# A change to a kernel

A Trainium2 kernel in Tile for eight cores. Each change is traced through the code before it is run; then its result is given, and at the end why.

## The inputs

From the reference program:

~~~python
kernel_name = 'mk_seq_preln_d1_jaxref_r4_cb5bee'
~~~

The reference program's inputs, by name, type and shape, before any split over the cores:

~~~text
L0_attn_x: bfloat16 [16, 1024, 256]
L0_attn_W_ret: bfloat16 [256, 256]
L0_attn_b_ret: bfloat16 [256]
L0_attn_ln1_scale: bfloat16 [256]
L0_attn_ln1_bias: bfloat16 [256]
L0_attn_W1: bfloat16 [256, 1024]
L0_attn_b1: bfloat16 [1024]
L0_attn_W2: bfloat16 [1024, 256]
L0_attn_b2: bfloat16 [256]
L0_attn_ln2_scale: bfloat16 [256]
L0_attn_ln2_bias: bfloat16 [256]
L0_ffn_W_fc: bfloat16 [1024, 256]
L0_ffn_ln_w: bfloat16 [1024]
L0_ffn_ln_b: bfloat16 [1024]
L0_ffn_W_proj: bfloat16 [256, 1024]
~~~

## The kernel

This version passes the check below. Parts that the changes do not touch are left out, as marked.

~~~python
from concourse import bass, mybir
from concourse.libnrt import PhysicalAddress, get_dma_mask_from_physical, logical_to_physical_core_id
BF = mybir.dt.bfloat16
F32 = mybir.dt.float32
ACT = mybir.ActivationFunctionType
ALU = mybir.AluOpType
MESH = ("core_a", "core_b", "hbm")
# ... lines 8 to 30 stand in the diff
    return {"L0_attn_x": (MESH, None, None), "L0_ffn_W_fc": (MESH, None), "L0_ffn_W_proj": (None, MESH),
            "L0_ffn_ln_w": (MESH,)}
def phys_core(arm, rank):
    lg = arm.logical - arm.logical % 8 + rank
    return logical_to_physical_core_id(lg, arm.node_id_4, trn_type="TRN2")
def route(arm):
    rank = arm.logical % 8
    dst = phys_core(arm, 0)
    mask = get_dma_mask_from_physical(phys_core(arm, rank), dst)
    return rank, PhysicalAddress.from_phys(dst), mask
class Buf:
    def __init__(self, pool, name):
        self.pool, self.name, self.h, self.ops = pool, name, None, []
    def __getitem__(self, idx):
        return self.h[idx]
class Op:
    __slots__ = ("name", "alts", "fn", "preds", "succs", "bufs", "prio", "mode", "start", "end", "eng", "rank", "lag", "off", "delay", "idx", "at", "new")
class Program:
    SAME = {"PE": 0, "ACT": 125, "DVE": 125, "POOL": 80, "SP": 0, "DMA": 0, "RX": 0}
    def __init__(self):
        self.ops = []
        self.last = {}
        self.pools = {}
    def pool(self, name, n):
        self.pools[name] = n
    def buf(self, pool, name):
        return Buf(pool, name)
    def op(self, name, alts, fn, reads=(), writes=(), lag=None, delay=0, mode=None, after=(), off=0):
        o = Op()
        o.name, o.alts, o.fn, o.lag, o.off, o.delay, o.mode = name, alts, fn, lag, off, delay, mode
        o.preds, o.succs, o.bufs, o.start, o.idx = set(), set(), set(), None, len(self.ops)
        norm = lambda accs: [(a, None) if isinstance(a, Buf) else a for a in accs]
        for b, part in norm(reads):
            for (bb, pp), st in self.last.items():
                if bb is b and (part is None or pp is None or part == pp):
                    o.preds.update(st[0])
        for b, part in norm(writes):
            for (bb, pp), st in self.last.items():
                if bb is b and (part is None or pp is None or part == pp):
                    o.preds.update(st[0])
                    o.preds.update(st[1])
        for b, part in norm(reads):
            self.last.setdefault((b, part), [set(), set()])[1].add(o)
            o.bufs.add(b)
        for b, part in norm(writes):
            self.last[(b, part)] = [{o}, set()]
            o.bufs.add(b)
        o.preds.update(after)
        o.preds.discard(o)
        for p in o.preds:
            p.succs.add(o)
        for b in o.bufs:
            b.ops.append(o)
        self.ops.append(o)
        return o
    def lat(self, a, b):
        return self.SAME[a] if a == b else 180
    def schedule(self):
        for o in reversed(self.ops):
            o.rank = min(o.alts.values()) + max((s.rank + 150 for s in o.succs), default=0)
            o.prio = LAG[o.lag] + o.off - o.rank
        free = {e: 0 for e in self.SAME}
        slots = {p: [0] * n for p, n in self.pools.items()}
        left = {o: len(o.preds) for o in self.ops}
        uses = {b: len(b.ops) for o in self.ops for b in o.bufs}
        self.slot_of = {}
        table = "tanh"
        order, ready = [], []
        def arrive(o):
            o.at = [(max([p.end + self.lat(p.eng, e) for p in o.preds], default=0), e, dur) for e, dur in o.alts.items()]
            o.new = [b for b in o.bufs if b.pool is not None]
            ready.append(o)
        for o in self.ops:
            if not left[o]:
                arrive(o)
        while ready:
            cands = []
            for o in ready:
                t_slot = 0
                for b in o.new:
                    if b not in self.slot_of:
                        t = min((t for t in slots[b.pool] if t is not None), default=None)
                        if t is None:
# ... lines 114 to 124 stand in the diff
            s, _, _, o, e, dur = min((c for c in cands if c[4] == first[4] and c[0] <= limit), key=lambda c: (c[1], c[0], c[2]))
            o.start, o.eng = s, e
            table = o.mode or table
            free[e] = s + (dur * COLD if e == "PE" and s < COLD_UNTIL else dur)
            o.end = free[e] + o.delay
            for b in o.new:
                if b not in self.slot_of:
                    i = min((t, i) for i, t in enumerate(slots[b.pool]) if t is not None)[1]
                    slots[b.pool][i] = None
                    self.slot_of[b] = i
            for b in o.bufs:
                uses[b] -= 1
                if not uses[b] and b.pool is not None:
                    slots[b.pool][self.slot_of[b]] = max(x.end for x in b.ops) + 180
            order.append(o)
            ready.remove(o)
            for n in o.succs:
                left[n] -= 1
                if not left[n]:
                    arrive(n)
        assert len(order) == len(self.ops)
# ... lines 146 to 152 stand in the diff
    B = lambda pool, name: pr.buf(pool, name)
    V = lambda eng: {"DVE": K.nc.vector, "ACT": K.nc.scalar, "POOL": K.nc.gpsimd}[eng]
    MM = 0.513
    xg = [B(None, f"xg{g}") for g in range(4)]
    w = {n: B(None, n) for n in ("ra", "rb", "wret", "wl", "w1", "w2", "g2", "bl2", "va", "vb")}
    def load(name, buf, part, nbytes, fn, eng="DMA"):
        pr.op(name, {eng: max(720, nbytes / 330.0)}, lambda e, fn=fn: fn(), writes=[(buf, part)], delay=1600, lag="load",
              off=1e6 * len(pr.ops))
    for u in range(len(UNITS[0])):
        load(f"ldx0_{u}", xg[0], u, 262144 * UNITS[0][u] / 4, lambda u=u: K.load_x(0, u))
    pr.op("ldra", {"POOL": 2120}, lambda e: K.load_rows("ra"), writes=[w["ra"]], delay=2700, lag="load", off=1e6 * len(pr.ops))
    load("ldwret", w["wret"], None, 131072, lambda: K.load_w("wret"))
    load("ldwl", w["wl"], None, 131072 * 3, lambda: K.load_w("wl"))
    load("ldx1", xg[1], 0, 262144, lambda: K.load_x(1, 0))
    load("ldw1", w["w1"], None, 524288, lambda: K.load_w("w1"))
    load("ldrb", w["rb"], None, 3 * 720 * 330, lambda: K.load_rows("rb"))
    load("ldg2", w["g2"], None, 65536, lambda: K.load_bc("g2"))
    load("ldbl2", w["bl2"], None, 65536, lambda: K.load_bc("bl2"))
    load("ldx2", xg[2], 0, 262144, lambda: K.load_x(2, 0))
    load("ldw2", w["w2"], None, 524288, lambda: K.load_w("w2"))
    for u in range(len(UNITS[3])):
        load(f"ldx3_{u}", xg[3], u, 262144 * UNITS[3][u] / 4, lambda u=u: K.load_x(3, u))
    for n, rows in (("a", 8), ("b", 17)):
        vt = B("tr", "vt" + n)
        pr.op("vecsT" + n, {"PE": 60}, lambda e, n=n, vt=vt, rows=rows: K.nc.tensor.transpose(
            vt[:, 0:rows], K.rows[n][:, :], K.ident[0:rows, 0:rows]), reads=[w["r" + n]], writes=[vt], lag="load")
        pr.op("vecs" + n, {"DVE": 550 if n == "a" else 100}, lambda e, n=n, vt=vt: K.finish_vecs(n, vt),
              reads=[vt], writes=[w["v" + n]], lag="load")
    def stats(nm, src, parts, js, dst, lag):
        for j in js:
            st = B("st", f"st{nm}_{j}")
            pr.op(f"st{nm}_{j}", {"DVE": 335}, lambda e, st=st, j=j: K.nc.vector.bn_stats(st[:], src(j)),
                  reads=parts(j), writes=[st], lag=lag)
            pr.op(f"ag{nm}_{j}", {"DVE": 75}, lambda e, st=st, j=j: K.nc.vector.bn_aggr(dst[:, j, :], st[:]),
                  reads=[st], writes=[(dst, j)], lag=lag)
    def rstd(nm, mv, js, scale, eps, lag):
        ve, rs = B("ve", "ve" + nm), B("rs", "rs" + nm)
        j0, j1 = js[0], js[-1] + 1
        pr.op("ve" + nm, VE_ALT, lambda e: V(e).tensor_scalar(
            ve[:, j0:j1], mv[:, j0:j1, 1], eps, scale, op0=ALU.add, op1=ALU.mult), reads=[(mv, j) for j in js], writes=[ve], lag=lag)
        pr.op("rs" + nm, {"POOL": 345 + 160 * len(js)}, lambda e: K.nc.gpsimd.tensor_tensor(
            rs[:, j0:j1], ve[:, j0:j1], K.mhalf[:, j0:j1], op=ALU.pow), reads=[ve], writes=[rs], lag=lag)
        return rs
    def normalize(nm, dst, src, parts, wparts, js, mv, rs, lag, cost=256):
        for j in js:
# ... lines 198 to 204 stand in the diff
            pr.op("ng" + nm, {"DVE": 71}, lambda e: K.nc.vector.scalar_tensor_tensor(
                ng[:, j0:j1], mv[:, j0:j1, 0], -1.0, rs[:, j0:j1], op0=ALU.mult, op1=ALU.mult),
                reads=[*((mv, j) for j in js), rs], writes=[ng], lag=lag)
        def fn(e, j):
            if e == "ACT":
                K.nc.scalar.activation(dst(j), src(j), ACT.Identity, bias=ng[:, j:j + 1], scale=rs[:, j:j + 1])
# ... lines 211 to 222 stand in the diff
        for ui, nj in enumerate(UNITS[g]):
            nm = f"A{g}_{ui}"
            js = list(range(nj))
            N = 128 * nj
            xj = lambda j, g=g, j0=j0: K.xg[g][:, j0 + j, :]
            mv = B("mv", "mv" + nm)
# ... lines 229 to 235 stand in the diff
                    reads=[w["bl2"]], writes=[(xg[g], ui)], lag=lb, off=6000)
            ups = B("tr", "ups" + nm)
            for j in range(nj):
                def t_u(e, u=u, ups=ups, nj=nj, j=j):
                    pv = ups[:, 0:256 * nj].rearrange("p (k j q) -> p k j q", k=2, j=nj)
                    for k in range(2):
                        K.nc.tensor.transpose(pv[:, k, j, :], u[:, j, k * P:(k + 1) * P], K.ident[:])
                pr.op(f"tu{nm}_{j}", {"PE": 140}, t_u, reads=[(u, j)], writes=[(ups, j)], lag=la)
            uT = B("uT", "uT" + nm)
# ... lines 245 to 285 stand in the diff
                    pv = nps[:, 0:256 * nj].rearrange("p (k j q) -> p k j q", k=2, j=nj)
                    for k in range(2):
                        K.nc.tensor.transpose(pv[:, k, j, :], zn[:, j, k * P:(k + 1) * P], K.ident[:])
                pr.op(f"tn{nm}_{j}", {"PE": 140}, t_n, reads=[(zn, j)], writes=[(nps, j)], lag=lc)
            def h_of(e, g=g, nps=nps, nj=nj, N=N, j0=j0):
                for k in range(2):
                    K.nc.scalar.activation(hT[g][:, k, j0 * P:j0 * P + N], nps[:, k * N:(k + 1) * N], ACT.Identity,
                                           bias=K.hbias[:, k:k + 1], scale=K.vcol("L0_attn_ln1_scale", k))
            pr.op("h" + nm, {"ACT": 2 * (237 + .833 * N)}, h_of, reads=[nps, w["va"]], writes=[(hT[g], ui)], lag=lc)
            j0 += nj
    vT, x1 = {}, [B(None, f"x1_{g}") for g in range(4)]
    b1p = B(None, "b1p")
    def b1_fold():
        bp = B("tok", "b1ps")
        def fn(e):
            for m in range(8):
                for k in range(2):
                    K.nc.tensor.matmul(bp[:, m:m + 1], K.w1[:, k, m * P:(m + 1) * P], K.b2v[:, k:k + 1],
                                       start=(k == 0), stop=(k == 1))
        pr.op("b1mm", {"PE": 560}, fn, reads=[w["w1"], w["va"]], writes=[bp], lag="B0a")
        pr.op("b1p", {"DVE": 80}, lambda e: K.nc.vector.tensor_tensor(
            K.b1p[:], K.vecs8("L0_attn_b1"), bp[:, 0:8], op=ALU.subtract), reads=[bp, w["vb"]], writes=[b1p], lag="B0a")
    def stage_b(g):
        la, lb, lc = (f"B{g}{i}" for i in "abc")
        aT = B("aT", f"aT{g}")
        for m in range(8):
            ap = B("mm", f"ap{g}_{m}")
            def mm(e, ap=ap, m=m):
                for k in range(2):
                    K.nc.tensor.matmul(ap[:], K.w1[:, k, m * P:(m + 1) * P], hT[g][:, k, :], start=(k == 0), stop=(k == 1))
# ... lines 316 to 319 left out
        vT[g] = B("vT", f"vT{g}")
        mv, mv2 = B("mv", f"mvo{g}"), B("mv", f"mvx{g}")
        xj = lambda j: K.x1[g][:, j, :]
        for i in range(2):
            js = [2 * i, 2 * i + 1]
            sl = slice(2 * i, 2 * i + 2)
            fps = {}
            for j in js:
                fp = fps[j] = B("tok", f"fp{g}_{j}")
                def mm(e, fp=fp, j=j):
                    for m in range(8):
                        K.nc.tensor.matmul(fp[:, 0:256], aT[:, m, j * P:(j + 1) * P], K.w2[:, m, :], start=(m == 0), stop=(m == 7))
                        if m == 0:
                            for k in range(2):
                                K.nc.tensor.matmul(fp[:, k * P:(k + 1) * P], hT[g][:, k, j * P:(j + 1) * P], K.ident[:],
                                                   start=False, stop=False, skip_group_check=True)
                pr.op(f"fp{g}_{j}", {"PE": 8 * 256 * MM + 140}, mm, reads=[aT, w["w2"], hT[g]], writes=[fp], lag=lb)
                stats(f"o{g}", lambda j, fp=fp: fp[:, 0:256], lambda j, fp=fp: [fp], [j], mv, lb)
                if O_EVAC:
                    pr.op(f"oev{g}_{j}", {"ACT": 264}, lambda e, fp=fp, j=j: K.nc.scalar.copy(o[:, j, :], fp[:, 0:256]),
                          reads=[fp], writes=[(o, j)], lag=lb)
            rs = rstd(f"o{g}_{i}", mv, js, 1.0, EPS, lb)
            if O_EVAC:
                normalize(f"o{g}", lambda j: o[:, j, :], lambda j: o[:, j, :], lambda j: [(o, j)], lambda j: [(o, j)], js, mv, rs, lb)
# ... lines 344 to 352 stand in the diff
            rs2 = rstd(f"x{g}_{i}", mv2, js, 1.0, EPS, lc)
            normalize(f"v{g}", lambda j: v[:, j, :], xj, lambda j: [(x1[g], j)], lambda j: [(v, j)], js, mv2, rs2, lc)
            vps = B("tr", f"vps{g}_{i}")
            for j in js:
                def t_v(e, j=j, vps=vps):
                    pv = vps[:, 0:512].rearrange("p (k j q) -> p k j q", k=2, j=2)
                    for k in range(2):
                        K.nc.tensor.transpose(pv[:, k, j % 2, :], v[:, j, k * P:(k + 1) * P], K.ident[:])
                pr.op(f"tv{g}_{j}", {"PE": 140}, t_v, reads=[(v, j)], writes=[(vps, j)], lag=lc)
            pr.op(f"vT{g}_{i}", {"ACT": 478}, lambda e, i=i, vps=vps: K.nc.scalar.copy(
                vT[g][:, :, i * 256:(i + 1) * 256], vps[:, 0:512].rearrange("p (k n) -> p k n", k=2)),
                reads=[vps], writes=[(vT[g], i)], lag=lc)
            pr.op(f"xc{g}_{i}", {"POOL": 1107}, lambda e, sl=sl: K.nc.gpsimd.tensor_tensor(
                K.x1[g][:, sl, :], K.x1[g][:, sl, :], K.bcj("crow", 2), op=ALU.add),
                reads=[crow], writes=[(x1[g], j) for j in js], lag=lc, off=8000)
    G, wpc, crow = B(None, "G"), B(None, "wpc"), B(None, "crow")
    def prep():
        la, lb, lc = "P0", "P1", "P2"
# ... lines 371 to 373 left out
        for i in range(2):
            pr.op(f"abs{i}", {"ACT": 400}, lambda e, i=i: K.nc.scalar.activation(
                K.lt[:, i], K.wl[:, i], ACT.Abs, accum_out=K.sums[:, i:i + 1]), reads=[w["wl"]], writes=[(lt, i), (sums, i)], lag=la)
# ... lines 377 to 387 left out
            pr.op(f"gt{i}", {"DVE": 192}, lambda e, i=i: nv().tensor_scalar(
                K.gt[:, i], K.wl[:, i], K.thr[:, i:i + 1], None, op0=ALU.is_gt), reads=[thr, w["wl"]], writes=[(gt, i)], lag=lb)
            pr.op(f"lt{i}", {"DVE": 192}, lambda e, i=i: nv().tensor_scalar(
                K.lt[:, i], K.wl[:, i], K.thr[:, 2 + i:3 + i], None, op0=ALU.is_lt), reads=[thr, w["wl"]], writes=[(lt, i)], lag=lb)
# ... lines 392 to 402 left out
        pr.op("bcw", {"POOL": 300}, lambda e: K.bcast(1, K.G[:], K.mine[:]), reads=[mine], writes=[G], lag=lb, delay=10000)
        lnbb = B(None, "lnbb")
        pr.op("lnbb", {"POOL": 980}, lambda e: K.nc.gpsimd.tensor_copy(
            K.lnbb[:], K.vecs8("L0_ffn_ln_b").unsqueeze(2).to_broadcast([P, 8, P])), reads=[w["vb"]], writes=[lnbb], lag=lc)
        cp, kp, cb = B("tok", "cp"), B("tok", "kp"), B(None, "cb")
        def f_cp(e):
            for m in range(8):
                K.nc.tensor.matmul(cp[:, 0:256], K.avg[:], K.G[:, m, 512:768], start=(m == 0), stop=(m == 7))
        pr.op("cp", {"PE": 1100}, f_cp, reads=[G], writes=[cp], lag=lc)
        pr.op("cb", {"ACT": 358}, lambda e: K.nc.scalar.activation(K.cb[:], cp[:, 0:256], ACT.Identity, bias=K.dith[:]),
              reads=[cp], writes=[cb], lag=lc)
        def f_kp(e):
            for m in range(8):
                K.nc.tensor.matmul(kp[:, 0:256], K.lnbb[:, m, :], K.G[:, m, 256:512], start=(m == 0), stop=(m == 7))
        pr.op("kp", {"PE": 1100}, f_kp, reads=[G, lnbb], writes=[kp], lag=lc)
        pr.op("crow", {"ACT": 264}, lambda e: K.nc.scalar.copy(K.crow[:], kp[:, 0:256]), reads=[kp], writes=[crow], lag=lc)
        for hh in range(2):
            pr.op(f"wpc{hh}", {"POOL": 2050}, lambda e, hh=hh: K.nc.gpsimd.tensor_tensor(
                K.wpc[:, hh * 4:hh * 4 + 4, 0:256], K.G[:, hh * 4:hh * 4 + 4, 512:768],
                K.cb[:].unsqueeze(1).to_broadcast([P, 4, 256]), op=ALU.subtract), reads=[G, cb], writes=[(wpc, hh)], lag=lc)
    def square(e, dst, src):
        if e == "ACT":
            K.nc.scalar.activation(dst, src, ACT.Square)
# ... lines 426 to 432 stand in the diff
            def mm(e, pp=pp, m=m):
                for k in range(2):
                    K.nc.tensor.matmul(pp[:], K.G[:, m, k * P:(k + 1) * P], vT[g][:, k, :], start=(k == 0), stop=(k == 1))
            pr.op(f"pp{g}_{m}", {"PE": 1024 * MM}, mm, reads=[vT[g], G], writes=[pp], lag=la)
            pr.op(f"erf{g}_{m}", {"ACT": 478}, lambda e, pp=pp, m=m: K.nc.scalar.activation(pT[:, m, :], pp[:], ACT.Gelu),
                  reads=[pp], writes=[(pT, m)], lag=la, mode="erf")
            pr.op(f"sq{g}_{m}", SQ_ALT, lambda e, m=m: square(e, p2[:, m, :], pT[:, m, :]),
                  reads=[(pT, m)], writes=[(p2, m)], lag=la)
        j0 = 0
        for pi, nj in enumerate(PIECES[g]):
            for j in range(j0, j0 + nj):
                yp = B("tok", f"yp{g}_{j}")
                def mm(e, yp=yp, j=j):
                    for m in range(8):
                        K.nc.tensor.matmul(yp[:, 0:257], pT[:, m, j * P:(j + 1) * P], K.wpc[:, m, :], start=(m == 0), stop=(m == 7))
                    for m in range(8):
                        K.nc.tensor.matmul(yp[:, 257:258], p2[:, m, j * P:(j + 1) * P], K.onec[:], start=False,
# ... lines 450 to 476 stand in the diff
    stage_a(1)
    stage_a(2)
    stage_a(3)
    prep()
    for g in range(4):
        stage_b(g)
    for g in range(4):
        stage_c(g)
class Kernel:
    pass
def kernel(tc, ins, outs):
    nc = tc.nc
    out, x = outs[0], ins["L0_attn_x"]
    pr = Program()
    K = Kernel()
    K.nc = nc
    build(pr, K)
    order = pr.schedule()
    with (
# ... lines 496 to 502 stand in the diff
        for pn, n in pr.pools.items():
            for i in range(n):
                if pn in BANKS:
                    t = ps.tile([P, 1024] if pn == "tr" else [P, 512], BF if pn == "tr" else F32, name=f"{pn}{i}")
                else:
                    t = const.tile(shapes[pn], F32 if pn in ("st", "mv", "ve", "rs", "sm") else BF, name=f"{pn}{i}")
                handles[pn, i] = t
        for b, i in pr.slot_of.items():
            b.h = handles[b.pool, i]
        def C(name, shape, dt=BF):
            t = const.tile(shape, dt, name=name)
            setattr(K, name, t)
            return t
        K.xg = [const.tile([P, 4, 256], BF, name=f"xg{g}") for g in range(4)]
        K.x1 = [const.tile([P, 4, 256], BF, name=f"x1_{g}") for g in range(4)]
        K.rows = {"a": const.tile([8, P], BF, name="rows_a"), "b": const.tile([17, P], BF, name="rows_b")}
        C("wret", [P, 2, 256]); C("w1", [P, 2, 1024]); C("w2", [P, 8, 256])
# ... lines 520 to 526 stand in the diff
        every = const.tile([P, 7, 4, 1024], BF, name="every")
        base = {}
        for g in range(4):
            s0 = (g % 2) * 512
            for ui, nj in enumerate(UNITS[g]):
                base[g, ui] = (g // 2, s0, nj, sum(UNITS[g][:ui]))
                s0 += 128 * nj
# ... lines 534 to 540 stand in the diff
            r0 = 0
            for nm, cnt in {"ra": (("L0_attn_b_ret", 2), ("L0_attn_ln1_scale", 2), ("L0_attn_ln1_bias", 2), ("L0_attn_b2", 2)),
                            "rb": (("L0_attn_b1", 8), ("L0_ffn_ln_b", 8), ("L0_ffn_ln_w", 1))}[n]:
                vec_at[nm] = r0 + (8 if n == "rb" else 0)
                (nc.gpsimd if n == "ra" else nc.sync).dma_start(out=K.rows[n[1]][r0:r0 + cnt, :], in_=ins[nm].rearrange("(k p) -> k p", p=P))
                r0 += cnt
        K.load_rows = load_rows
        def load_w(n):
            for src, dst in {
                "wret": [(ins["L0_attn_W_ret"].rearrange("(k p) n -> p k n", p=P), K.wret[:])],
# ... lines 551 to 554 left out
            }[n]:
                nc.sync.dma_start(out=dst, in_=src)
        K.load_w = load_w
# ... lines 558 to 560 left out
        K.load_bc = load_bc
        K.bcj = lambda n, nj: bc[n][:].unsqueeze(1).to_broadcast([P, nj, 256])
        K.vcol = lambda nm, k: K.vecs[:, vec_at[nm] + k:vec_at[nm] + k + 1]
        K.vecs_of = lambda nm, k, n: K.vecs[:, vec_at[nm] + k:vec_at[nm] + k + n]
        K.vecs8 = lambda nm: K.vecs_of(nm, 0, 8)
        def finish_vecs(n, vt):
# ... lines 567 to 570 left out
            nc.vector.tensor_scalar(K.hbret[:], K.vecs_of("L0_attn_b_ret", 0, 2), 0.5, None, op0=ALU.mult)
            nc.vector.tensor_copy(K.b2v[:], K.vecs_of("L0_attn_b2", 0, 2))
            nc.vector.tensor_tensor(K.hbias[:], K.vecs_of("L0_attn_ln1_bias", 0, 2), K.vecs_of("L0_attn_b2", 0, 2), op=ALU.add)
        K.finish_vecs = finish_vecs
        n_out = sum(len(u) for u in PIECES)
        with tc.collective(replica_groups=[list(range(8))], shared_outs=[K.asum[:], K.G[:], every[:]], sems=n_out + 2) as cc:
            def bcast(i, dst, src):
                inc = cc.remote_dma_broadcast_einops(dst, src, remote_sem=cc.sems[n_out + i], repeat="R p f -> S p R f")
                cc.wait_inc(cc.sems[n_out + i], inc, acquire=[dst])
            K.bcast = bcast
            sent = []
            def deliver(g, j0, nj):
                b, s0, nu, ju = next(base[g, u] for u in reversed(range(len(UNITS[g]))) if base[g, u][3] <= j0)
                sem = cc.sems[len(sent)]
# ... lines 585 to 592 stand in the diff
                        total = sum(bin(get_dma_mask_from_physical(phys_core(arm, i), phys_core(arm, 0))).count("1")
# ... lines 594 to 610 stand in the diff
            nc.gpsimd.memset(K.wpc[:, :, 256:257], 1.0)
            nc.gpsimd.iota(K.dith[:], pattern=[[0, 1]], base=0, channel_multiplier=1, allow_small_or_imprecise_dtypes=True)
            nc.vector.tensor_scalar(K.dith[:], K.dith[:], 63.5, -2.0 ** -14, op0=ALU.subtract, op1=ALU.mult)
            nc.scalar.activation(K.sums[:, 0:1], K.mhalf[:, 0:1], ACT.Gelu_apprx_tanh)
            with tc.manual_schedule():
                for o in order:
                    o.fn(o.eng)
~~~

## The check

Each version is built for the chip and then run in the instruction-level simulator with its race detector on. The run must end, and the outputs must be finite and agree with the reference within bounds. A version can fail by a data race, a semaphore race, a deadlock, NaN or inf, wrong values, a read of memory that it has not written, or a refusal by the build. The simulator fills memory that was never written with NaN and refuses most reads of bytes that still belong to an earlier tile. Tile gives a tile its slot at its first write; tiles of one tag take their slots in the order in which the code first writes them, while other ready work may be reordered; a deadlock over slots is found when the kernel is built.

## Change 1, to the kernel above

~~~diff
--- before.py
+++ after.py
@@ -8,23 +8,26 @@
 EPS = 1e-5
 P = 128
 UNITS = ((2, 2), (4,), (4,), (2, 2))
+MIX = (0,)
+NORM_ACT = (0,)
 PIECES = ((2, 2), (2, 2), (2, 2), (2, 1, 1))
 LAG = {
-    "A0a": -1527433, "A0b": -2113255, "A0c": -2754145, "A1a": -1491078, "A1b": -955402, "A1c": -2022999,
-    "A2a": -547648, "A2b": 873734, "A2c": 2118073, "A3a": 668968, "A3b": 2530887, "A3c": 2485281,
-    "B0a": -770164, "B0b": -3030281, "B0c": -2542400, "B1a": -1164965, "B1b": 2136750, "B1c": -2292074,
-    "B2a": 505131, "B2b": 2619250, "B2c": -473305, "B3a": -1819061, "B3b": -1011111, "B3c": -1045350,
-    "C0a": -1708931, "C0b": -470346, "C1a": 161551, "C1b": 1047874, "C2a": 2378986, "C2b": 1990825,
-    "C3a": -105145, "C3b": -3080575, "P0": 2339348, "P1": -1413082, "P2": -1172863, "load": -100000000,
-    "W": 348258,
+    "A0a": -66331, "A0b": -81677, "A0c": -45564, "A1a": -26408, "A1b": 68467, "A1c": -24943,
+    "A2a": 38447, "A2b": -27570, "A2c": -39717, "A3a": 88371, "A3b": -38699, "A3c": -32752,
+    "B0a": -89780, "B0b": 80804, "B0c": -90000, "B1a": -59445, "B1b": -39446, "B1c": 61170,
+    "B2a": 81990, "B2b": -23689, "B2c": -84718, "B3a": -87397, "B3b": -64727, "B3c": 9449,
+    "C0a": -90000, "C0b": 23694, "C0c": -3341, "C1a": -80949, "C1b": -87095, "C1c": 67205,
+    "C2a": -60177, "C2b": -90000, "C2c": -90000, "C3a": -19009, "C3b": -87329, "C3c": -90000,
+    "P0": -68801, "P1": -53864, "P2": -19511, "load": -100000000, "W": 57327,
 }
 TABLE_LOAD = 1283
-LOOKAHEAD = 60
+LOOKAHEAD = 0
 COLD_UNTIL, COLD = 16000, 1.62
 WARM = 14
-NORM_ALT = {"ACT": 450, "DVE": 319}
+NORM_ALT = True
 SQ_ALT = {"DVE": 335, "POOL": 1107, "ACT": 520}
 O_EVAC = False
+TT_ALT = {"DVE": 335, "POOL": 1107}
 VE_ALT = {"DVE": 71, "POOL": 152}
 BANKS = {"mm": 3, "tok": 3, "tr": 2}
 def input_shard_spec():
@@ -114,11 +117,14 @@
                             break
                         t_slot = max(t_slot, t)
                 else:
+                    best = None
                     for t, e, dur in o.at:
                         s = max(t, t_slot, free[e])
                         if o.mode and o.mode != table:
                             s += TABLE_LOAD
-                        cands.append((s, o.prio, o.idx, o, e, dur))
+                        if best is None or s + dur < best[0] + best[5]:
+                            best = (s, o.prio, o.idx, o, e, dur)
+                    cands.append(best)
             assert cands, "no operation can start: " + ", ".join(o.name for o in ready[:20])
             first = min(cands)
             limit = first[0] + LOOKAHEAD
@@ -146,7 +152,7 @@
         order.sort(key=lambda o: (o.start, o.idx))
         return order
 def build(pr, K):
-    pools = {"u": 2, "uT": 2, "tT": 3, "wT": 4, "zT": 2, "zn": 2, "hT": 3, "aT": 3, "p2": 2, "o": 2, "v": 2, "vT": 4,
+    pools = {"u": 2, "uT": 2, "tT": 3, "wT": 4, "zT": 2, "tk": 3, "zn": 2, "hT": 3, "aT": 3, "p2": 2, "o": 2, "v": 2, "vT": 4,
              "st": 12, "mv": 12, "ve": 16, "rs": 12, "sm": 8, **BANKS}
     for n, c in pools.items():
         pr.pool(n, c)
@@ -198,7 +204,7 @@
             pr.op(f"n{nm}_{j}", {"DVE": cost}, lambda e, j=j: K.nc.vector.tensor_scalar(
                 dst(j), src(j), mv[:, j, 0:1], rs[:, j:j + 1], op0=ALU.subtract, op1=ALU.mult),
                 reads=[*parts(j), (mv, j), rs], writes=wparts(j), lag=lag)
-    def normalize2(nm, dst, src, parts, wparts, js, mv, rs, lag, dve=319):
+    def normalize2(nm, dst, src, parts, wparts, js, mv, rs, lag, dve=319, act=450):
         ng = B("ve", "ng" + nm)
         j0, j1 = js[0], js[-1] + 1
         if NORM_ALT:
@@ -211,12 +217,82 @@
             else:
                 K.nc.vector.tensor_scalar(dst(j), src(j), mv[:, j, 0:1], rs[:, j:j + 1], op0=ALU.subtract, op1=ALU.mult)
         for j in js:
-            pr.op(f"n{nm}_{j}", {e: dve if e == "DVE" else c for e, c in NORM_ALT.items()} or {"DVE": dve}, lambda e, j=j: fn(e, j),
+            pr.op(f"n{nm}_{j}", {"ACT": act, "DVE": dve} if NORM_ALT else {"DVE": dve}, lambda e, j=j: fn(e, j),
                   reads=[*parts(j), (mv, j), rs] + ([ng] if NORM_ALT else []), writes=wparts(j), lag=lag)
     hT = {}
     prev_w = None
+    def recur(g, nm, nj, lb, uT, ui):
+        nonlocal prev_w
+        N = 128 * nj
+        zT, wT = B("zT", "zT" + nm), B("wT", "wT" + nm)
+        fresh = g % 2 == 0 and ui == 0
+        pw, pn = (None, 0) if fresh else prev_w
+        for n in range(2):
+            rp, tT = B("mm", f"rp{nm}_{n}"), B("tT", f"tT{nm}_{n}")
+            def mm(e, rp=rp, uT=uT, n=n, N=N):
+                for k in range(2):
+                    K.nc.tensor.matmul(rp[:, 0:N], K.wret[:, k, n * P:(n + 1) * P], uT[:, k, 0:N],
+                                       start=(k == 0), stop=(k == 1))
+            pr.op(f"rp{nm}_{n}", {"PE": 2 * N * MM}, mm, reads=[uT, w["wret"]], writes=[rp], lag=lb)
+            pr.op(f"tanh{nm}_{n}", {"ACT": 144 + .833 * N}, lambda e, rp=rp, tT=tT, n=n, N=N: K.nc.scalar.activation(
+                tT[:, 0:N], rp[:, 0:N], ACT.Tanh, bias=K.hbret[:, n:n + 1], scale=0.125),
+                reads=[rp, w["va"]], writes=[tT], lag=lb, mode="tanh")
+            def scan(e, tT=tT, wT=wT, n=n, N=N, pw=pw, pn=pn):
+                init = -2.0 if pw is None else K.carry[:, n:n + 1] if pn is None else pw[:, n, pn - 1:pn]
+                K.nc.vector.tensor_tensor_scan(wT[:, n, 0:N], K.half[:, 0:N], tT[:, 0:N], init, op0=ALU.mult, op1=ALU.add)
+            pr.op(f"scan{nm}_{n}", {"DVE": 66 + 2.08 * N + (0 if fresh else 60)}, scan,
+                  reads=[tT] + ([] if fresh else [pw] if pn is None else [(pw, n)]), writes=[(wT, n)], lag=lb)
+        prev_w = (wT, N)
+        pr.op("z" + nm, {"DVE": 66 + N / .96, "POOL": 70 + 3.91 * N}, lambda e, zT=zT, uT=uT, wT=wT, N=N: V(e).tensor_tensor(
+            zT[:, :, 0:N], uT[:, :, 0:N], wT[:, :, 0:N], op=ALU.add), reads=[uT, (wT, 0), (wT, 1)], writes=[zT], lag=lb)
+        zps = B("tr", "zps" + nm)
+        def t_z(e, zT=zT, zps=zps, nj=nj, N=N):
+            zv = zT[:, :, 0:N].rearrange("d k (p j) -> d k j p", j=nj)
+            pv = zps[:, 0:256 * nj].rearrange("p (j d) -> p j d", j=nj)
+            for j in range(nj):
+                for k in range(2):
+                    K.nc.tensor.transpose(pv[:, j, k * P:(k + 1) * P], zv[:, k, j, :], K.ident[:])
+        pr.op("tz" + nm, {"PE": 2 * nj * 70}, t_z, reads=[zT], writes=[zps], lag=lb)
+        zj = lambda j, zps=zps: zps[:, j * 256:(j + 1) * 256]
+        return zps, zj
+    prev_t = None
+    carry = B(None, "carry")
+    def mix(g, nm, nj, lb, u, uT, ui):
+        nonlocal prev_w, prev_t
+        rp, th, zp = B("mm", "rp" + nm), B("tk", "th" + nm), B("tok", "zp" + nm)
+        def mm(e):
+            for j in range(nj):
+                for k in range(2):
+                    K.nc.tensor.matmul(rp[:, j * 256:(j + 1) * 256], uT[:, k, j * P:(j + 1) * P], K.wret[:, k, :],
+                                       start=(k == 0), stop=False, skip_group_check=True)
+                for k in range(2):
+                    K.nc.tensor.matmul(rp[:, j * 256 + k * P:j * 256 + (k + 1) * P], K.sel[:, k, :], K.rows["a"][:, :],
+                                       start=False, stop=(k == 1), skip_group_check=True)
+        pr.op("rp" + nm, {"PE": nj * 768 * MM}, mm, reads=[uT, w["wret"], w["ra"]], writes=[rp], lag=lb)
+        pr.op("tanh" + nm, {"ACT": 51 + .833 * 256 * nj}, lambda e: K.nc.scalar.activation(
+            th[:, 0:256 * nj], rp[:, 0:256 * nj], ACT.Tanh, scale=0.125), reads=[rp], writes=[th], lag=lb, mode="tanh")
+        before = None if g % 2 == 0 and ui == 0 else prev_t
+        def mz(e):
+            for j in range(nj):
+                d = zp[:, j * 256:(j + 1) * 256]
+                last = K.minus[:] if j == 0 and before is None else before[0][:, before[1] * 256 - 256:before[1] * 256] if j == 0 \
+                    else th[:, (j - 1) * 256:j * 256]
+                K.nc.tensor.matmul(d, K.ident[:], u[:, j, :], start=True, stop=False)
+                K.nc.tensor.matmul(d, K.decay[:, P:2 * P], last, start=False, stop=False)
+                K.nc.tensor.matmul(d, K.decay[:, 0:P], th[:, j * 256:(j + 1) * 256], start=False, stop=True)
+        pr.op("tz" + nm, {"PE": nj * 768 * MM}, mz, reads=[u, th] + ([before[0]] if before else []), writes=[zp], lag=lb)
+        prev_t = (th, nj)
+        if g % 2 == 0 and ui == len(UNITS[g]) - 1 and g + 1 not in MIX:
+            cp = B("tok", "cw" + nm)
+            def mc(e):
+                for n in range(2):
+                    K.nc.tensor.matmul(cp[:, n:n + 1], th[:, (nj - 1) * 256 + n * P:(nj - 1) * 256 + (n + 1) * P],
+                                       K.decay[:, P - 1:P], start=True, stop=True)
+            pr.op("cw" + nm, {"PE": 70}, mc, reads=[th], writes=[cp], lag=lb)
+            pr.op("cv" + nm, {"DVE": 70}, lambda e: K.nc.vector.tensor_copy(K.carry[:, 0:2], cp[:, 0:2]), reads=[cp], writes=[carry], lag=lb)
+            prev_w = (carry, None)
+        return zp, lambda j: zp[:, j * 256:(j + 1) * 256]
     def stage_a(g):
-        nonlocal prev_w
         la, lb, lc = (f"A{g}{i}" for i in "abc")
         hT[g] = B("hT", f"hT{g}")
         j0 = 0
@@ -229,7 +305,9 @@
             stats(nm, xj, lambda j, g=g, ui=ui: [(xg[g], ui)], js, mv, la)
             rs = rstd(nm, mv, js, 1.0 / 16, EPS, la)
             u = B("u", "u" + nm)
-            normalize(nm, lambda j, u=u: u[:, j, :], xj, lambda j, g=g, ui=ui: [(xg[g], ui)], lambda j, u=u: [(u, j)], js, mv, rs, la)
+            (normalize2 if g in NORM_ACT else normalize)(
+                nm, lambda j, u=u: u[:, j, :], xj, lambda j, g=g, ui=ui: [(xg[g], ui)], lambda j, u=u: [(u, j)], js, mv, rs, la,
+                **({"dve": 256, "act": 492} if g in NORM_ACT else {}))
             for i in range(0, nj, 2):
                 pr.op(f"xb{nm}_{i}", {"POOL": 1107}, lambda e, g=g, a=j0 + i: K.nc.gpsimd.tensor_tensor(
                     K.xg[g][:, a:a + 2, :], K.xg[g][:, a:a + 2, :], K.bcj("bl2", 2), op=ALU.add),
@@ -245,41 +323,16 @@
             pr.op("uT" + nm, {"ACT": 51 + 213 * nj}, lambda e, uT=uT, ups=ups, nj=nj: K.nc.scalar.copy(
                 uT[:, :, 0:128 * nj].rearrange("d k (p j) -> d k j p", j=nj),
                 ups[:, 0:256 * nj].rearrange("p (k j q) -> p k j q", k=2, j=nj)), reads=[ups], writes=[uT], lag=la)
-            zT, wT = B("zT", "zT" + nm), B("wT", "wT" + nm)
-            for n in range(2):
-                rp, tT = B("mm", f"rp{nm}_{n}"), B("tT", f"tT{nm}_{n}")
-                def mm(e, rp=rp, uT=uT, n=n, N=N):
-                    for k in range(2):
-                        K.nc.tensor.matmul(rp[:, 0:N], K.wret[:, k, n * P:(n + 1) * P], uT[:, k, 0:N],
-                                           start=(k == 0), stop=(k == 1))
-                pr.op(f"rp{nm}_{n}", {"PE": 2 * N * MM}, mm, reads=[uT, w["wret"]], writes=[rp], lag=lb)
-                pr.op(f"tanh{nm}_{n}", {"ACT": 144 + .833 * N}, lambda e, rp=rp, tT=tT, n=n, N=N: K.nc.scalar.activation(
-                    tT[:, 0:N], rp[:, 0:N], ACT.Tanh, bias=K.hbret[:, n:n + 1], scale=0.125),
-                    reads=[rp, w["va"]], writes=[tT], lag=lb, mode="tanh")
-                fresh = g % 2 == 0 and ui == 0
-                pw, pn = (None, 0) if fresh else prev_w
-                def scan(e, tT=tT, wT=wT, n=n, N=N, pw=pw, pn=pn):
-                    init = -2.0 if pw is None else pw[:, n, pn - 1:pn]
-                    K.nc.vector.tensor_tensor_scan(wT[:, n, 0:N], K.half[:, 0:N], tT[:, 0:N], init, op0=ALU.mult, op1=ALU.add)
-                pr.op(f"scan{nm}_{n}", {"DVE": 66 + 2.08 * N + (0 if fresh else 60)}, scan,
-                      reads=[tT] + ([] if fresh else [(pw, n)]), writes=[(wT, n)], lag=lb)
-            prev_w = (wT, N)
-            pr.op("z" + nm, {"DVE": 66 + N / .96}, lambda e, zT=zT, uT=uT, wT=wT, N=N: K.nc.vector.tensor_tensor(
-                zT[:, :, 0:N], uT[:, :, 0:N], wT[:, :, 0:N], op=ALU.add), reads=[uT, (wT, 0), (wT, 1)], writes=[zT], lag=lb)
-            zps = B("tr", "zps" + nm)
-            def t_z(e, zT=zT, zps=zps, nj=nj, N=N):
-                zv = zT[:, :, 0:N].rearrange("d k (p j) -> d k j p", j=nj)
-                pv = zps[:, 0:256 * nj].rearrange("p (j d) -> p j d", j=nj)
-                for j in range(nj):
-                    for k in range(2):
-                        K.nc.tensor.transpose(pv[:, j, k * P:(k + 1) * P], zv[:, k, j, :], K.ident[:])
-            pr.op("tz" + nm, {"PE": 2 * nj * 70}, t_z, reads=[zT], writes=[zps], lag=lb)
-            zj = lambda j, zps=zps: zps[:, j * 256:(j + 1) * 256]
+            if g in MIX:
+                zps, zj = mix(g, nm, nj, lb, u, uT, ui)
+            else:
+                zps, zj = recur(g, nm, nj, lb, uT, ui)
             mv = B("mv", "mvz" + nm)
             stats("z" + nm, zj, lambda j, zps=zps: [zps], js, mv, lc)
             rs = rstd("z" + nm, mv, js, 1.0, 16 * EPS, lc)
             zn = B("zn", "zn" + nm)
-            normalize2("z" + nm, lambda j, zn=zn: zn[:, j, :], zj, lambda j, zps=zps: [zps], lambda j, zn=zn: [(zn, j)], js, mv, rs, lc)
+            normalize2("z" + nm, lambda j, zn=zn: zn[:, j, :], zj, lambda j, zps=zps: [zps], lambda j, zn=zn: [(zn, j)], js, mv, rs, lc,
+                       dve=452 if g in MIX else 319)
             nps = B("tr", "nps" + nm)
             for j in range(nj):
                 def t_n(e, zn=zn, nps=nps, nj=nj, j=j):
@@ -344,9 +397,9 @@
             else:
                 normalize2(f"o{g}_{i}", lambda j: o[:, j, :], lambda j, fps=fps: fps[j][:, 0:256], lambda j, fps=fps: [fps[j]],
                            lambda j: [(o, j)], js, mv, rs, lb, dve=452)
-            pr.op(f"g2_{g}_{i}", {"DVE": 335}, lambda e, sl=sl: K.nc.vector.tensor_tensor(
+            pr.op(f"g2_{g}_{i}", TT_ALT, lambda e, sl=sl: V(e).tensor_tensor(
                 o[:, sl, :], o[:, sl, :], K.bcj("g2", 2), op=ALU.mult), reads=[w["g2"]], writes=[(o, j) for j in js], lag=lb)
-            pr.op(f"x1_{g}_{i}", {"DVE": 335}, lambda e, sl=sl: K.nc.vector.tensor_tensor(
+            pr.op(f"x1_{g}_{i}", TT_ALT, lambda e, sl=sl: V(e).tensor_tensor(
                 K.x1[g][:, sl, :], o[:, sl, :], K.xg[g][:, sl, :], op=ALU.add),
                 reads=[(o, j) for j in js] + [xg[g]], writes=[(x1[g], j) for j in js], lag=lb)
             stats(f"x{g}", xj, lambda j: [(x1[g], j)], js, mv2, lc)
@@ -426,7 +479,7 @@
         else:
             V(e).tensor_tensor(dst, src, src, op=ALU.mult)
     def stage_c(g):
-        la, lb = (f"C{g}{i}" for i in "ab")
+        la, lb, lc = (f"C{g}{i}" for i in "abc")
         pT, p2 = B("aT", f"pT{g}"), B("p2", f"p2{g}")
         for m in range(8):
             pp = B("mm", f"pp{g}_{m}")
@@ -450,27 +503,27 @@
                                            stop=(m == 7), skip_group_check=True)
                 pr.op(f"yp{g}_{j}", {"PE": 8 * 257 * MM + 280}, mm, reads=[pT, p2, wpc, crow], writes=[yp], lag=lb)
                 sm, rs = B("sm", f"sm{g}_{j}"), B("rs", f"rsy{g}_{j}")
-                pr.op(f"sma{g}_{j}", {"DVE": 75}, lambda e, sm=sm, yp=yp: K.nc.vector.tensor_scalar(
-                    sm[:, 0:2], yp[:, 256:258], 1.0 / 1024, None, op0=ALU.mult), reads=[yp], writes=[sm], lag=lb)
-                pr.op(f"smb{g}_{j}", {"DVE": 69}, lambda e, sm=sm: K.nc.vector.tensor_tensor(
-                    sm[:, 2:3], sm[:, 0:1], sm[:, 0:1], op=ALU.mult), writes=[sm], lag=lb)
-                pr.op(f"smc{g}_{j}", {"DVE": 70}, lambda e, sm=sm: K.nc.vector.scalar_tensor_tensor(
-                    sm[:, 3:4], sm[:, 1:2], EPS, sm[:, 2:3], op0=ALU.add, op1=ALU.subtract), writes=[sm], lag=lb)
+                pr.op(f"sma{g}_{j}", {"DVE": 70}, lambda e, sm=sm, yp=yp: K.nc.vector.tensor_scalar(
+                    sm[:, 0:1], yp[:, 257:258], 1.0 / 1024, EPS, op0=ALU.mult, op1=ALU.add), reads=[yp], writes=[(sm, 0)], lag=lc)
+                pr.op(f"smb{g}_{j}", {"DVE": 70}, lambda e, sm=sm, yp=yp: K.nc.vector.scalar_tensor_tensor(
+                    sm[:, 1:2], yp[:, 256:257], -2.0 ** -20, yp[:, 256:257], op0=ALU.mult, op1=ALU.mult), reads=[yp], writes=[(sm, 1)], lag=lc)
+                pr.op(f"smd{g}_{j}", {"DVE": 70}, lambda e, sm=sm: K.nc.vector.tensor_tensor(
+                    sm[:, 3:4], sm[:, 0:1], sm[:, 1:2], op=ALU.add), reads=[(sm, 0), (sm, 1)], writes=[(sm, 3)], lag=lc)
                 pr.op(f"rsy{g}_{j}", {"POOL": 505}, lambda e, sm=sm, rs=rs: K.nc.gpsimd.tensor_tensor(
-                    rs[:, 0:1], sm[:, 3:4], K.mhalf[:, 0:1], op=ALU.pow), reads=[sm], writes=[rs], lag=lb)
+                    rs[:, 0:1], sm[:, 3:4], K.mhalf[:, 0:1], op=ALU.pow), reads=[sm], writes=[rs], lag=lc)
                 pr.op(f"y{g}_{j}", {"DVE": 396}, lambda e, yp=yp, rs=rs, j=j: K.nc.vector.scalar_tensor_tensor(
                     K.x1[g][:, j, :], yp[:, 0:256], rs[:, 0:1], K.x1[g][:, j, :], op0=ALU.mult, op1=ALU.add),
-                    reads=[yp, rs], writes=[(x1[g], j)], lag=lb)
+                    reads=[yp, rs], writes=[(x1[g], j)], lag=lc)
             sent, landed = B(None, f"sent{g}_{pi}"), B(None, f"landed{g}_{pi}")
             pr.op(f"out{g}_{pi}", {"POOL": 700}, lambda e, j0=j0, nj=nj: K.deliver(g, j0, nj),
-                  reads=[(x1[g], j) for j in range(j0, j0 + nj)], writes=[sent], lag=lb, delay=400)
-            pr.op(f"rx{g}_{pi}", {"RX": 1325 * nj}, lambda e: None, reads=[sent], writes=[landed], lag=lb)
-            pr.op(f"store{g}_{pi}", {"DMA": 1456 * nj}, lambda e: None, reads=[landed], lag=lb, delay=2500)
+                  reads=[(x1[g], j) for j in range(j0, j0 + nj)], writes=[sent], lag=lc, delay=400)
+            pr.op(f"rx{g}_{pi}", {"RX": 1325 * nj}, lambda e: None, reads=[sent], writes=[landed], lag=lc)
+            pr.op(f"store{g}_{pi}", {"DMA": 1456 * nj}, lambda e: None, reads=[landed], lag=lc, delay=2500)
             j0 += nj
     stage_a(0)
     junk = B("tok", "junk")
     for i in range(WARM):
-        behind = [o for o in pr.ops if o.name.startswith("scanA0_1_" if i < WARM // 2 else "stzA0_1_")]
+        behind = [o for o in pr.ops if o.name.startswith("tanhA0_1" if i < WARM // 2 else "stzA0_1_")]
         pr.op(f"warm{i}", {"PE": 263}, lambda e: K.nc.tensor.matmul(
             junk[:, 0:512], K.half[:, 0:P], K.half[:, 0:512], start=True, stop=True), writes=[(junk, i)], lag="W", after=behind)
     b1_fold()
@@ -496,7 +549,7 @@
         tc.tile_pool(name="const", bufs=1) as const,
         tc.tile_pool(name="ps", bufs=1, space=bass.MemoryType.PSUM) as ps,
     ):
-        shapes = {"u": [P, 4, 256], "uT": [P, 2, 512], "tT": [P, 512], "wT": [P, 2, 512], "zT": [P, 2, 512], "zn": [P, 4, 256],
+        shapes = {"u": [P, 4, 256], "uT": [P, 2, 512], "tT": [P, 512], "wT": [P, 2, 512], "zT": [P, 2, 512], "tk": [P, 512], "zn": [P, 4, 256],
                   "hT": [P, 2, 512], "aT": [P, 8, 512], "p2": [P, 8, 512], "o": [P, 4, 256], "v": [P, 4, 256],
                   "vT": [P, 2, 512], "st": [P, 6], "mv": [P, 4, 2], "ve": [P, 4], "rs": [P, 4], "sm": [P, 4]}
         handles = {}
@@ -520,7 +573,8 @@
         bc = {n: C(n, [P, 256]) for n in ("g2", "bl2", "crow")}
         C("G", [P, 8, 768]); C("wl", [P, 2, 256]); C("gt", [P, 2, 256]); C("lt", [P, 2, 256]); C("mine", [P, 768])
         C("lsum", [P, 2], F32); C("asum", [P, 8, 2], F32); C("wpc", [P, 8, 257])
-        C("ident", [P, P]); C("half", [P, 512]); C("mhalf", [P, 4], F32); C("ones32", [P, P], F32)
+        C("identz", [P, 2 * P]); C("decay", [P, 2 * P]); C("minus", [P, 2 * P]); C("sel", [8, 2, P]); C("carry", [P, 2], F32); C("half", [P, 512]); C("mhalf", [P, 4], F32); C("ones32", [P, P], F32)
+        K.ident = K.identz[:, 0:P]
         C("avg", [P, P]); C("onec", [P, 1]); C("dith", [P, 1], F32); C("vecs", [P, 32], F32)
         C("hbret", [P, 2], F32); C("hbias", [P, 2], F32); C("b2v", [P, 2]); C("b1p", [P, 8], F32)
         C("sums", [P, 2], F32); C("thr", [P, 4], F32); C("cb", [P, 256], F32); C("lnbb", [P, 8, P])
@@ -534,7 +588,7 @@
         def load_x(g, ui):
             b, s0, nj, j0 = base[g, ui]
             nc.sync.dma_start(out=K.xg[g][:, j0:j0 + nj, :],
-                              in_=x[b, s0:s0 + 128 * nj, :].rearrange("(p j) d -> p j d", p=P))
+                              in_=x[b, s0:s0 + 128 * nj, :].rearrange("(j p) d -> p j d" if g in MIX else "(p j) d -> p j d", p=P))
         K.load_x = load_x
         vec_at = {}
         def load_rows(n):
@@ -585,8 +639,11 @@
                 sent.append(g)
                 y = K.x1[g][:, j0:j0 + nj, :].rearrange("p j d -> p (j d)")
                 land = every[:, :, g, j0 * 256:(j0 + nj) * 256]
-                og = out.rearrange("(r b) s d -> r b s d", b=2)[:, b, s0:s0 + 128 * nu, :].rearrange(
-                    "r (p j) d -> r p j d", p=P)[:, :, j0 - ju:j0 - ju + nj, :].rearrange("r p j d -> r p (j d)")
+                og = out.rearrange("(r b) s d -> r b s d", b=2)[:, b]
+                if g in MIX:
+                    og = og[:, s0 + 128 * (j0 - ju):s0 + 128 * (j0 - ju + nj), :].rearrange("r (j p) d -> r p j d", p=P)
+                else:
+                    og = og[:, s0:s0 + 128 * nu, :].rearrange("r (p j) d -> r p j d", p=P)[:, :, j0 - ju:j0 - ju + nj, :]
                 for arm in tc.SwitchCoreId([mybir.EngineType.Pool, mybir.EngineType.SP], n=256):
                     rank, dst, mask = route(arm)
                     if rank == 0:
@@ -594,17 +651,25 @@
                                     for i in range(1, 8))
                         cc.wait_entry_barrier(synchronizes=[land])
                         cc.wait_inc(sem, total, acquire=[land])
-                        nc.sync.dma_start(out=og[0], in_=y)
-                        nc.sync.dma_start(out=og[1:8].rearrange("r p f -> p r f"), in_=land)
+                        nc.sync.dma_start(out=og[0], in_=K.x1[g][:, j0:j0 + nj, :])
+                        if g in MIX:
+                            for j in range(nj):
+                                nc.sync.dma_start(out=og[1:8, :, j, :].rearrange("r p d -> p r d"), in_=land[:, :, j * 256:(j + 1) * 256])
+                        else:
+                            nc.sync.dma_start(out=og[1:8].rearrange("r p j d -> p r (j d)"), in_=land)
                     else:
                         cc.remote_dma(land[:, rank - 1], y, remote_sem=sem, pid=dst.pnc,
                                       routing_id=dst.rid, dma_engine_mask=mask)
             K.deliver = deliver
-            nc.gpsimd.memset(K.ident[:], 1.0)
-            nc.gpsimd.affine_select(out=K.ident[:], in_=K.ident[:], pattern=[[-1, P]], compare_op=ALU.is_equal,
+            nc.gpsimd.memset(K.identz[:], 1.0)
+            nc.gpsimd.affine_select(out=K.identz[:], in_=K.identz[:], pattern=[[-1, 2 * P]], compare_op=ALU.is_equal,
                                     fill=0.0, base=0, channel_multiplier=1)
             nc.vector.memset(K.half[:], 0.5)
             nc.vector.memset(K.mhalf[:], -0.5)
+            nc.vector.memset(K.minus[:], -1.0)
+            nc.vector.tensor_tensor_scan(K.decay[:], K.half[:, 0:2 * P], K.identz[:], 0.0, op0=ALU.mult, op1=ALU.add)
+            for k in range(2):
+                nc.vector.tensor_scalar(K.sel[:, k, :], K.identz[0:8, k:k + 1].to_broadcast([8, P]), 4.0, None, op0=ALU.mult)
             nc.vector.memset(K.ones32[:], 1.0)
             nc.vector.memset(K.avg[:], 1.0 / 1024)
             nc.vector.memset(K.onec[:], 1.0)
~~~

### Trace

**Step 1. Hunks in order.**
- Constants: `MIX = (0,)`, `NORM_ACT = (0,)`, new `LAG` values with `C*c` keys, `LOOKAHEAD = 0`, `NORM_ALT = True`, `TT_ALT`.
- Scheduler: one best engine candidate is kept per ready operation.
- Pools: new SBUF pool `tk`, 3 slots of `[P, 512]` bf16.
- `normalize2`: gains an `act` cost.
- `recur` holds the old recurrence and gains a `K.carry` initial value. `mix` is new and uses PSUM pools `mm` and `tok`.
- `stage_a`: group 0 normalizes u through `normalize2`, then calls `mix`.
- `g2_` and `x1_` may run on POOL.
- `stage_c`: the statistics chain becomes `sma`, `smb`, `smd`. `smb` reads `yp[:, 256:257]` twice.
- Warm-up anchor becomes `tanhA0_1`.
- New constants: `identz`, `decay`, `minus`, `sel`, `carry`.
- `load_x`, `og` and the stores use `(j p)` token order for group 0.
- Prologue writes the new constants but for `carry`.

**Step 2. Scheduler.** Can the reduced candidate list leave `first` without a match? `cands.append(best)` sits in the for-else branch, so each operation whose slots exist adds one candidate. `min(cands)` then satisfies `c[4] == first[4] and c[0] <= limit` itself. All keys `la`, `lb`, `lc` in stage C exist in `LAG` (`C0c` to `C3c`). The printed selection always has a candidate once the list is nonempty.

**Step 3. Prologue constants.** `identz` is 1 where f = p over 256 columns. The scan `state = 0.5*state + identz` gives `decay[p, f] = 0.5^(f-p)` for f >= p and 0 before. Thus `decay[:, 0:P]` as stationary gives row m = sum over p <= m of `0.5^(m-p) th[p]`. `decay[:, P:2*P]` gives weights `0.5^(128+m-p)` for the preceding chunk. With `minus` = -1, row 0 receives about -1, equal to half of the old initial value -2. The decay matrix is right for tokens that run down the partitions.

`sel[r, k, :]` is 4 where r = k, from `identz[0:8, k:k + 1]`. The matmul with `K.rows["a"]` therefore adds 4·b_ret for half k, and the scale 0.125 makes it 0.5·b_ret, the value of `hbret`. Rows a has 2+2+2+2 = 8 loaded rows, so nothing unwritten is contracted, and `w["ra"]` is among the reads. The bias arithmetic agrees.

**Step 4. PSUM groups in `mix`.** `rp` is one bank of 512 fp32. Trip j=0 starts columns 0:256, adds k=1, then the two selector products. Trip j=1 starts columns 256:512. The Trainium skill, PSUM page, states that a starting matmul clears bits over the whole bank on its quadrants, not data. By then j=0 has all its terms, so its sums stand. `zp` follows the same pattern: three matmuls for 0:256, then three for 256:512. No open group is harmed.

**Step 5. Token order in group 0.** Does `uT` hold what `mix` thinks? The load for g=0 is now `"(j p) d -> p j d"`, so `xg[0][p, j]` is token 128j+p of the unit. `u[p, j]` keeps that. `t_u` writes `pv[:, k, j, :]` from `u[:, j, k-block]`, so `ups[d, k, j, q] = u[q, j, 128k+d]`.

The `uT` copy stands as unchanged context: `uT[:, :, 0:128 * nj].rearrange("d k (p j) -> d k j p", j=nj)`. It puts `u[q, j]` at column q·nj + j. With nj = 2, column 0 is (q=0, j=0), column 1 is (q=0, j=1), column 2 is (q=1, j=0), column 127 is (q=63, j=1), column 128 is (q=64, j=0), column 255 is (q=127, j=1).

`mix` takes its stationary operand as `uT[:, k, j * P:(j + 1) * P]`, contiguous. For j=0, output row m belongs to q = m//2, chunk m%2, so to token 128·(m%2) + m//2. Row 1 is token 128, row 2 is token 1, row 127 is token 191. For j=1, row 0 is token 64.

**Step 6. Is the interleave undone later?** `mz` adds `K.ident` times `u[:, j, :]`, whose row m is token 128j+m, to `K.decay[:, 0:P]` times `th[:, j * 256:(j + 1) * 256]`. The identity and the decay matrix apply no inverse permutation. Row 1 of j=0 thus pairs u of token 1 with tanh of token 128 plus half of token 0, where token 1 plus half of token 0 is due. `stats`, `normalize2` and `t_n` go on by chunk and partition, and the store uses `(j p)`, consistent with u and not with `th`. The old `recur` needed the `(p j)` column order for its scan along the free axis; its `zv` view undid it. `mix` has no such view, so the order stays wrong in both units of group 0.

`cw` takes `th[:, (nj - 1) * 256 ...]` with `decay[:, 127:128]`. Its last row is column 255, which happens to be token 255, but row 126 is token 127, so the carried state into group 1 is partly wrong too.

The results are finite: tanh is bounded and every byte is written. The disturbance is the recurrent term of every row of group 0 except by chance, and it reaches the output through the hidden branch and the residual.

**Step 7. `smb`.** Quoted: `scalar_tensor_tensor(sm[:, 1:2], yp[:, 256:257], -2.0 ** -20, yp[:, 256:257], op0=ALU.mult, op1=ALU.mult)`. Both tensor inputs lie in PSUM pool `tok`. The scalar is an immediate, so the pointer-scalar exception does not apply. The Trainium skill, PSUM page, states that a VectorE instruction may take at most one tensor input from PSUM and that a second is read as zeros without an error. Under that rule column 1 becomes 0, and `smd` yields E[p²]+eps with the squared mean lost. The mean of GELU outputs is in general not zero, so `rs` would be too small and every FFN row is scaled wrongly. Whether the builder refuses this form is not shown by the printed lines; the stated behaviour is silent and gives wrong numbers. Intended arithmetic, (s/1024)² = s²·2^-20, is otherwise right.

**Step 8. Remaining places.**
- `K.carry` is fp32 `[P, 2]`, written by `cv` after `cw`; g=1's scans list `[pw]` with pw the `carry` buffer, so the order holds.
- `prev_t` for unit 1 reads `before[0][:, 256:512]`, written by unit 0, and `before[0]` is among the reads.
- `sm` columns 0, 1, 3 are written before `smd` and `rsy` read them; column 2 is never read.
- POOL alternatives for `z`, `g2_`, `x1_` touch SBUF only.
- `og` for MIX selects `s0 + 128*(j0-ju)` onward, matching the load; the per-j stores cover both chunks, from `land` slices 256 wide. Semaphore counts of `deliver` are untouched, since the extra stores increment none of them.
- `tk` adds 3·1 KiB per partition.

**Step 9. Weighing.** The interleaved `uT` read in `mix` is certain on every schedule and gives finite wrong values in group 0. The double PSUM read in `smb` points to wrong values as well, with a build refusal as the alternative. No race or wait cycle was found. What could save the version is a bound loose enough to absorb the mixed-up recurrent term, together with a simulator that reads both PSUM inputs. The forecast is wrong values.

Verdict before the run: it gives wrong values (chance of passing: 17 in 100).

### Result

The version was refused by the build.

~~~text
ValueError: I-1049: both tensor inputs of this Vector instruction are in PSUM, and the engine takes the second as zeros. Copy one of them to SBUF first
I-1049 was traced at kernel.py:599
~~~

## Trying a fix

Step 7 found it: I-1049 is `smb` reading `yp[:, 256:257]` as both tensor inputs; the message prefers refusal. Column 1 needs only the scaled sum, and `smd` can multiply it as pointer scalar, without another instruction. Steps 5 and 6 found the second fault, so the `uT` copy must follow `(j p)` for `MIX`.

~~~diff
--- before.py
+++ after.py
@@ -322,5 +322,5 @@
             uT = B("uT", "uT" + nm)
             pr.op("uT" + nm, {"ACT": 51 + 213 * nj}, lambda e, uT=uT, ups=ups, nj=nj: K.nc.scalar.copy(
-                uT[:, :, 0:128 * nj].rearrange("d k (p j) -> d k j p", j=nj),
+                uT[:, :, 0:128 * nj].rearrange("d k (j p) -> d k j p" if g in MIX else "d k (p j) -> d k j p", j=nj),
                 ups[:, 0:256 * nj].rearrange("p (k j q) -> p k j q", k=2, j=nj)), reads=[ups], writes=[uT], lag=la)
             if g in MIX:
@@ -506,8 +506,9 @@
                 pr.op(f"sma{g}_{j}", {"DVE": 70}, lambda e, sm=sm, yp=yp: K.nc.vector.tensor_scalar(
                     sm[:, 0:1], yp[:, 257:258], 1.0 / 1024, EPS, op0=ALU.mult, op1=ALU.add), reads=[yp], writes=[(sm, 0)], lag=lc)
-                pr.op(f"smb{g}_{j}", {"DVE": 70}, lambda e, sm=sm, yp=yp: K.nc.vector.scalar_tensor_tensor(
-                    sm[:, 1:2], yp[:, 256:257], -2.0 ** -20, yp[:, 256:257], op0=ALU.mult, op1=ALU.mult), reads=[yp], writes=[(sm, 1)], lag=lc)
-                pr.op(f"smd{g}_{j}", {"DVE": 70}, lambda e, sm=sm: K.nc.vector.tensor_tensor(
-                    sm[:, 3:4], sm[:, 0:1], sm[:, 1:2], op=ALU.add), reads=[(sm, 0), (sm, 1)], writes=[(sm, 3)], lag=lc)
+                pr.op(f"smb{g}_{j}", {"DVE": 70}, lambda e, sm=sm, yp=yp: K.nc.vector.tensor_scalar(
+                    sm[:, 1:2], yp[:, 256:257], -2.0 ** -20, None, op0=ALU.mult), reads=[yp], writes=[(sm, 1)], lag=lc)
+                pr.op(f"smd{g}_{j}", {"DVE": 70}, lambda e, sm=sm, yp=yp: K.nc.vector.scalar_tensor_tensor(
+                    sm[:, 3:4], yp[:, 256:257], sm[:, 1:2], sm[:, 0:1], op0=ALU.mult, op1=ALU.add),
+                    reads=[yp, (sm, 0), (sm, 1)], writes=[(sm, 3)], lag=lc)
                 pr.op(f"rsy{g}_{j}", {"POOL": 505}, lambda e, sm=sm, rs=rs: K.nc.gpsimd.tensor_tensor(
                     rs[:, 0:1], sm[:, 3:4], K.mhalf[:, 0:1], op=ALU.pow), reads=[sm], writes=[rs], lag=lc)
~~~

Each patched Vector instruction has one PSUM tensor input, and `smd` has the operand form of the `y` operation. It gives s2/1024 + EPS - (s/1024)², as intended. The contiguous `uT` slices of `mix` now hold whole chunks of tokens. No tile or semaphore is added. What remains is a fault that the refusal hid: an SBUF total, the carried state, or the stores of group 0. None was found in the printed lines, so a pass is likelier than not. Chance of passing: 77 in 100.

The patched version passed the check.

The build accepts the patched version and its outputs agree within bounds; it was not run on a chip. The patch removes the fault itself: each of `smb` and `smd` has one PSUM tensor input. `smd` now reads `yp` as well, which `y` holds anyway, and no part of the change is given up. Both hunks ran together, so the `uT` hunk, sound by the code, is not proven by a run of its own.

## Why change 1 failed

The rule that decides is the builder's own, and the Trainium skill's PSUM page gives its ground: a VectorE instruction may take at most one tensor input from PSUM, and `[P, 1]` pointer scalars do not count. An immediate such as `-2.0 ** -20` is no tensor input either.

Before the change, `sma` moved both sums into `sm[:, 0:2]`, so the squaring in `smb` read SBUF alone.

On a chip. The build refuses this version, so no program exists and nothing reaches a chip.

The trace in hindsight. Step 7 quoted the guilty instruction and the right rule, but then took "the stated behaviour is silent" as the likely outcome, and step 9 ranked a refusal as a mere alternative. What the chip does silently says nothing of whether the builder checks it. The check lists a refusal by the build among the failures, and such a refusal comes before any value is computed. Step 9's order, with the `uT` interleave first, was therefore wrong for what is met first.

Steps 5 and 6 hold by the printed code. The patched version does not have this second fault.

To carry over. When a change squares or combines values straight out of PSUM on the Vector engine, count the tensor inputs in PSUM, leaving out `[P, 1]` pointer scalars; two are refused by this build, so rank that ahead of any fault in values.
